# A change to a kernel

A Trainium2 kernel in raw Bass. Each change is traced through the code before it is run; then its result is given, and at the end why.

## The inputs

From the reference program:

~~~python
kernel_name = 'mk_gps_d1_gnn_r8_0a5db4'
~~~

The reference program's inputs, by name, type and shape:

~~~text
x: float32 [1250, 1024]
src: int32 [40000]
dst: int32 [40000]
L0_gnn_W_self0: float32 [1024, 1024]
L0_gnn_W_neigh0: float32 [1024, 1024]
L0_gnn_b0: float32 [1024]
L0_gnn_W_self1: float32 [1024, 1024]
L0_gnn_W_neigh1: float32 [1024, 1024]
L0_gnn_b1: float32 [1024]
L0_mix_Wq: float32 [1024, 1024]
L0_mix_Wk: float32 [1024, 1024]
L0_mix_Wv: float32 [1024, 1024]
L0_mix_proj: float32 [1024, 256]
L0_ffn_Wq: float32 [4, 1024, 1024]
L0_ffn_bq: float32 [4, 1024]
L0_ffn_Wk: float32 [4, 1024, 1024]
L0_ffn_bk: float32 [4, 1024]
L0_ffn_Wv: float32 [4, 1024, 1024]
L0_ffn_bv: float32 [4, 1024]
L0_ffn_Wg1: float32 [1024, 128]
L0_ffn_bg1: float32 [128]
L0_ffn_Wg2: float32 [128, 4]
L0_ffn_bg2: float32 [4]
L0_ffn_Wo: float32 [1024, 1024]
L0_ffn_bo: float32 [1024]
~~~

## The kernel

This version passes the check below. Parts that the changes do not touch are left out, as marked.

~~~python
import concourse.bass as bass
from concourse import mybir
from contextlib import ExitStack
class Count:
    def __init__(self):
        self.n, self.turn, self.per = 0, None, 0
    def add(self):
        self.n += 1
        return self.n if self.turn is None else self.turn * self.per + self.n
    def enter(self, turn, per):
        self.turn, self.per, self.start = turn, per, self.n
    def leave(self, turns):
        assert self.n - self.start == self.per, (self.n - self.start, self.per)
        self.turn, self.n = None, self.start + self.per * turns
def gps_layer_kernel(nc, x, src, dst, W_self0, W_neigh0, b0, W_self1, W_neigh1, b1,
                     mWq, mWk, mWv, proj, fWq, fbq, fWk, fbk, fWv, fbv, Wg1, bg1, Wg2, bg2,
                     Wo, bo, out, adj, base, y0hi, y0lo, s0T, x2d, qhi, qlo, khi, klo, vhi, vlo,
                     degrow):
    f32, f32r = mybir.dt.float32, mybir.dt.float32r
    bf16, f16, i32 = mybir.dt.bfloat16, mybir.dt.float16, mybir.dt.int32
    u32 = mybir.dt.uint32
    ALU, ACT, AX = mybir.AluOpType, mybir.ActivationFunctionType, mybir.AxisListType
    ds = bass.ds
    R, D = x.shape
    T = 125
    NT = R // T
    KB = D // 128
    E = src.shape[0]
    ET = E // T
    GE = 4
    NG = ET // GE
    RING = 4 * GE
    PF_ = proj.shape[1]
    PB = PF_ // 128
    DW = 32
    NW = -(-R // DW)
    AW = NW * DW
    KW = NT * DW
    NE = fWq.shape[0]
    H, HD = 16, 64
    WQ = 256
    NQ = D // WQ
    CH = [(0, 418), (418, 416), (834, 416)]
    CM = CH[0][1]
    HB = 4
    UN = 3 * NT
    LAG = 3
    SCORES_AT = [3 * t for t in range(NT)]
    ROWS_AT = [min(q + 3, UN - 1) for q in SCORES_AT]
    OUT_AT = [(4, 5, 7, 8, 10, 11), (4, 6, 7, 9, 10, 12), (5, 6, 8, 9, 10, 12)]
    OUT_STEPS = {}
# ... lines 52 to 54 left out
    MG = [(0, 4), (4, 8), (8, NT)]
    SCH = [(0, 512), (512, 512), (1024, R - 1024)]
    SCALE = 0.125
    FAST_MAX = 4096.0
    assert R == NT * T and E == ET * T and ET == NG * GE and NW % 2 == 0
    ctx = ExitStack()
    with ctx:
        def sb(name, shape, dt=f32):
            return ctx.enter_context(nc.sbuf_tensor(name, shape, dt))
        def sem(name):
            return ctx.enter_context(nc.semaphore(name))
# ... lines 66 to 69 left out
        deginv = sb("deginv", [T, NT])
# ... lines 71 to 76 left out
        qkvb = sb("qkvb", [128, 3 * KB])
# ... lines 78 to 83 left out
        wsel = sb("wsel", [128, 2])
# ... lines 85 to 87 left out
        ARENA = 208160
# ... lines 89 to 91 left out
        def at(name, shape, dt, offset):
            return nc.alloc_sbuf_tensor_at(name, shape, dt, offset=base_at + offset)
# ... lines 94 to 98 left out
        Wh = [at(f"Wh{i}", [128, KB, WQ], f32r, o + 8192 * i) for i in range(2)]
        Wl = [at(f"Wl{i}", [128, KB, WQ], f32r, o + 16384 + 8192 * i) for i in range(2)]
# ... lines 101 to 118 left out
        adjr = at("adjr", [T, NT, AW], f32r, G0)
# ... lines 120 to 126 left out
        L = G0 + 32768
# ... lines 128 to 154 left out
        deginvB = at("deginvB", [128, R], f32, 203136)
# ... lines 156 to 167 left out
        wst2 = at("wst2", [128, 2, 2, KB // 2, WQ], f32, G0)
        b3 = at("b3", [NE, 3, D], f32, V0)
        QK0 = [80000, 80000 + 20096, G0, G0 + 20096]
        KH = [at(f"KH{i}", [128, R], f32r, QK0[i]) for i in range(HB)]
        QS = [at(f"QS{i}", [128, R], f32r, QK0[i] + 5024) for i in range(HB)]
        KM = [at(f"KM{i}", [HD + 2, R], f32r, QK0[i] + 10048) for i in range(HB)]
        QM = [at(f"QM{i}", [HD + 2, R], f32r, QK0[i] + 15072) for i in range(HB)]
        VS = [at(f"VS{i}", [T, NT, 2 * HD], f32r, V0 + 5120 * i) for i in range(2)]
        VL = [at(f"VL{i}", [T, NT, HD], f32r, V0 + 10240 + 2560 * i) for i in range(2)]
        EX = [at(f"EX{i}", [T, CM], f32, V0 + 15360 + 1696 * i) for i in range(3)]
        EH = [at(f"EH{i}", [T, CM], f32r, V0 + 20448 + 1696 * i) for i in range(4)]
        EL = [at(f"EL{i}", [T, CM], f32r, V0 + 27232 + 1696 * i) for i in range(4)]
        RB = at("RB", [HD, CM], f32, V0 + 34016)
        OB = [at(f"OB{i}", [128, CM], f32, V0 + 35712 + 1696 * i) for i in range(2)]
        MB = at("MB", [T, 2, HD + 2], f32r, V0 + 39104)
# ... lines 183 to 185 left out
        ps = ctx.enter_context(nc.psum_tensor("ps", [128, 8 * 512], f32))
        def bank(i, p=128, n=512, c=0):
            return ps[0:p, 512 * i + c:512 * i + c + n]
# ... lines 189 to 192 left out
        N, HI, STORED = {}, {}, {}
# ... lines 194 to 203 left out
        END, ST_END = n, st
        ORDER = ["Mq", "Mk", "KV", "Y0", "S0", "Y1", "S1", "Q", "K", "V", "O"]
        SIZE = dict(zip(names, tiles))
        def slot_free(ph, u, i):
            k = ORDER.index(ph)
            before = 0 if k == 0 else N[ORDER[k - 1]] + SIZE[ORDER[k - 1]] * (3 + u) // 4
            same = N[ph] + SIZE[ph] * (1 + u) // 4
            if isinstance(i, int):
                return (before, same)[i]
            return i * (same - before) + before
# ... lines 214 to 217 left out
        WRDY = {k: 4 * i for i, k in enumerate(["Mq", "Mk", "Y0", "S0", "Y1", "S1", "Q", "K", "V", "O"])}
# ... lines 219 to 225 left out
        s_we = [sem(f"s_we{k}") for k in range(2)]
        s_wv = sem("s_wv")
        s_gp = sem("s_gp")
        s_whi = sem("s_whi")
        s_comb = sem("s_comb")
        s_wready = sem("s_wready")
# ... lines 232 to 244 left out
        s_winev = sem("s_winev")
# ... lines 246 to 248 left out
        s_dinv = sem("s_dinv")
        s_adj = sem("s_adj")
        s_row = sem("s_row")
# ... lines 252 to 280 left out
        s_x2 = [sem(f"s_x2{k}") for k in range(2)]
        s_x2n = sem("s_x2n")
        s_pool = sem("s_pool")
        s_gmm = sem("s_gmm")
        s_ghid = sem("s_ghid")
        s_gate = sem("s_gate")
# ... lines 287 to 306 left out
        def wait_apart(eng, sem_, value):
            eng.wait_ge(sem_, value)
            if not isinstance(value, int):
                eng.sem_inc(s_passed, 1)
        @block.sync
        def _(sp):
# ... lines 313 to 335 left out
            def store_cols(ph, outs, tb, per_quarter_blocks=2):
                with sp.Fori(0, 2) as i:
                    for j in range(12):
                        u, b, c = j // 6, j // 3 % 2, j % 3
                        c0, cn = CH[c]
                        slot = (N[ph] + j) % 4
                        sp.wait_ge(s_done, i * 12 + (4 + N[ph] + j + 1))
                        for o_, t_ in zip(outs, tb):
                            dst_ = o_[ds(i * 512 + (2 * u + b) * 128, 128), c0:c0 + cn]
                            sp.dma_start(dst_, t_[:, slot, 0:cn]).then_inc(s_st[slot], 16)
            def store_rows(ph, outs, tb):
                with sp.Fori(0, 2) as i:
                    for j in range(2 * NT):
                        u, t = j // NT, j % NT
                        slot = (N[ph] + j) % 4
                        sp.wait_ge(s_done, i * (2 * NT) + (4 + N[ph] + j + 1))
                        for o_, t_ in zip(outs, tb):
                            sp.dma_start(o_[t * T:(t + 1) * T, ds(i * 512 + u * WQ, WQ)], t_[0:T, slot, 0:WQ])\
                              .then_inc(s_st[slot], 16)
            def stored(ph_next):
                for k in range(4):
                    sp.wait_ge(s_st[k], STORED[ph_next])
            store_rows("Y0", [y0hi, y0lo], y0t)
            store_cols("S0", [s0T], [s0t])
            sp.wait_ge(s_winev, 2 + NW)
            sp.dma_start(adj.rearrange("(b p) d -> p b d", p=T), adjr[:, :, :].bitcast(f32)).then_inc(s_adj, 16)
            stored("HT")
            y0v = [a.rearrange("(s p) c -> p s c", p=T) for a in (y0hi, y0lo)]
            for blk in range(KB):
                if blk >= 2:
                    sp.wait_ge(s_acc, N["HT"] + 3 * (blk - 1))
                for a_, d_ in zip(y0v, (y0sh, y0sl)):
                    sp.dma_start(d_[blk % 2][:, :, :].bitcast(f32), a_[:, :, blk * 128:(blk + 1) * 128])\
                      .then_inc(s_y0[blk % 2], 16)
                for c, (c0, cn) in enumerate(CH):
                    m = 3 * blk + c
                    if m >= 2:
                        sp.wait_ge(s_zt, m - 1)
                    elif m == 0:
                        sp.wait_ge(s_deg, len(CH))
                    sp.dma_start(s0c[:, m % 2, 0:cn], s0T[blk * 128:(blk + 1) * 128, c0:c0 + cn])\
                      .then_inc(s_s0[m % 2], 16)
            sp.wait_ge(s_dinv, 3)
            sp.dma_start(degrow.rearrange("(a n) -> a n", a=1), deginvB[0:1, :]).then_inc(s_row, 16)
            sp.wait_ge(s_row, 16)
            with nc.allow_non_contiguous_dma(reason="one small column layout"):
                sp.dma_start(deginv[:, :], degrow.rearrange("(t p) -> p t", p=T)).then_inc(s_row, 16)
            store_rows("S1", [base], [bs])
            stored("X2")
            sp.wait_ge(s_acc, N["X2"])
            sp.wait_ge(s_adj, 16)
            adv = adj.rearrange("(b p) d -> p b d", p=T)
            for t in range(NT + 1):
                if t < NT:
                    if t >= 2:
                        sp.wait_ge(s_acc, N["X2"] + 2 * (t - 1))
                    sp.dma_start(adt[t % 2][:, :, :].bitcast(f32), adv[:, :, t * T:(t + 1) * T])\
                      .then_inc(s_at[t % 2], 16)
                    if t >= 2:
                        sp.wait_ge(s_done, 4 + N["X2"] + 2 * (t - 1))
                    sp.dma_start(b2[:, t % 2, :], base[t * T:(t + 1) * T, :]).then_inc(s_b2[t % 2], 16)
                if t >= 1:
                    sp.wait_ge(s_done, 4 + N["X2"] + 2 * t)
                    sp.dma_start(x2d[(t - 1) * T:t * T, :], x2s[:, (t - 1) % 2, :]).then_inc(s_x2[(t - 1) % 2], 16)
                if t == 0:
                    sp.dma_start(wg1[:, :, :], Wg1.rearrange("(k p) n -> p k n", p=128)).then_inc(s_gw, 16)
# ... lines 402 to 412 left out
            def load_qk(h):
                k, rows = h % HB, slice(h * HD, (h + 1) * HD)
                for d_, a_ in ((KH[k][0:HD], khi), (KH[k][HD:128], khi), (QS[k][0:HD], qhi), (QS[k][HD:128], qlo),
                               (KM[k][0:HD], klo), (QM[k][0:HD], qhi)):
                    sp.dma_start(d_.bitcast(f32), a_[rows, :]).then_inc(s_qk[k], 16)
            def load_v(h):
                k, cols = h % 2, slice(h * HD, (h + 1) * HD)
                for d_, a_ in ((VS[k][:, :, 0:HD], vhi), (VL[k][:, :, :], vlo)):
                    sp.dma_start(d_.bitcast(f32), a_.rearrange("(s p) c -> p s c", p=T)[:, :, cols])\
                      .then_inc(s_v[k], 16)
# ... lines 423 to 438 left out
            for k in range(4):
                sp.wait_ge(s_st[k], ST_END)
            sp.wait_ge(s_x2[0], 16 * (NT // 2))
            sp.wait_ge(s_x2[1], 16 * (NT // 2))
        @block.gpsimd
        def _(g):
# ... lines 445 to 452 left out
            g.iota(iot[:, :], pattern=[[1, KW]], base=0, channel_multiplier=0, **imp).then_inc(s_const, 1)
            g.iota(tk[:, :], pattern=[[KW, NW]], base=0, channel_multiplier=0, **imp).then_inc(s_const, 1)
            g.iota(iotw[:, :], pattern=[[1, NW]], base=0, channel_multiplier=0, **imp).then_inc(s_const, 1)
            g.iota(iot4[:, :], pattern=[[1, NE]], base=0, channel_multiplier=0, **imp).then_inc(s_const, 1)
            g.iota(pcol[:, 0:1], pattern=[[0, 1]], base=NG, channel_multiplier=-1, **imp).then_inc(s_const, 1)
            g.iota(pcol[:, 1:2], pattern=[[0, 1]], base=1, channel_multiplier=1, **imp).then_inc(s_const, 1)
            gp = [1]
            def split_half(w, u, kh, hi_value):
                g.tensor_copy(Wh[u][:, 4 * kh:4 * kh + 4, :], w).then_inc(s_gp, 1)
                g.wait_ge(s_gp, hi_value)
                g.tensor_sub(Wl[u][:, 4 * kh:4 * kh + 4, :], w, Wh[u][:, 4 * kh:4 * kh + 4, :].bitcast(f32))\
                 .then_inc(s_wready, 1)
            def cols_(i, u):
                c0 = i * 512 + u * WQ
                return slice(c0, c0 + WQ) if isinstance(i, int) else ds(c0, WQ)
            def quarters(ph, w, loads):
                wv = w.rearrange("(k p) n -> p k n", p=128)
                with g.Fori(0, 2) as i:
                    for u in range(2):
                        g.wait_ge(s_wready, i * 4 + (2 * (WRDY[ph] + u) + 2))
                        for kh in range(2):
                            g.dma_start(Wst[:, kh, :, :], wv[:, 4 * kh:4 * kh + 4, cols_(i, u)])\
# ... lines 475 to 481 left out
            def mix_load(q, kh):
                wv = (mWq, mWk)[q // 4].rearrange("(k p) n -> p k n", p=128)
                g.dma_start(Wst[:, kh, :, :], wv[:, 4 * kh:4 * kh + 4, cols_(q % 4 // 2, q % 2)]).then_inc(s_w[kh], 16)
            for kh in range(2):
                mix_load(0, kh)
            for q in range(8):
                for kh in range(2):
                    g.wait_ge(s_whi, 2 * q + kh + 1)
                    g.tensor_sub(Wl[q % 2][:, 4 * kh:4 * kh + 4, :], Wst[:, kh, :, :],
                                 Wh[q % 2][:, 4 * kh:4 * kh + 4, :].bitcast(f32)).then_inc(s_wready, 1)
                    if q < 7:
                        g.wait_ge(s_wready, 2 + 2 * q + kh + 1)
                        mix_load(q + 1, kh)
            for t in range(NT):
# ... lines 496 to 499 left out
            wst_rows = Wst[:, :, :, :].rearrange("p a b c -> p (a b c)").rearrange("p (e n) -> p e n", e=2)
            g.wait_ge(s_wready, 2 * WRDY["Y0"] + 2)
            for j in range(4):
                if j:
# ... lines 504 to 506 left out
            g.wait_ge(s_wt, 16)
            quarters("Y0", W_neigh0, 8)
            quarters("S0", W_self0, 12)
            quarters("Y1", W_neigh1, 16)
            quarters("S1", W_self1, 20)
            g.wait_ge(s_gate, 1)
            e1 = g.value_load(gidx[0:1, 0:1], min_val=0, max_val=NE - 1)
            e2 = g.value_load(gidx[0:1, 1:2], min_val=0, max_val=NE - 1)
            def expert_load(q, kh):
                wv = (fWq, fWk, fWv)[q // 4].rearrange("e (k p) n -> p e k n", p=128)
                for a, e in enumerate((e1, e2)):
                    g.dma_start(wst2[:, kh, a, :, :], wv[:, ds(e, 1), 4 * kh:4 * kh + 4, q % 4 * WQ:(q % 4 + 1) * WQ]
                                .rearrange("p e k n -> p (e k) n")).then_inc(s_we[kh], 16)
            for kh in range(2):
                expert_load(0, kh)
            for k in range(2):
                g.wait_ge(s_x2[k], 16 * (NT // 2))
            for q in range(12):
                for kh in range(2):
                    g.wait_ge(s_comb, 2 * q + kh + 1)
                    if kh == 0:
                        g.wait_ge(s_acc, slot_free("QKV"[q // 4], q % 2, q % 4 // 2))
                    gp[0] += 1
                    split_half(wst2[:, kh, 0, :, :], q % 2, kh, gp[0])
                    if q < 11:
                        g.wait_ge(s_wready, 2 * WRDY["Q"] + 2 + 2 * q + kh + 1)
                        expert_load(q + 1, kh)
            g.wait_ge(s_acc, N["O"])
            for k in range(4):
                g.wait_ge(s_st[k], STORED["O"])
            for k in range(HB):
                g.memset(KM[k][HD:HD + 2, :].bitcast(f32), 1.0).then_inc(s_fill, 1)
                g.wait_ge(s_fill, k + 1)
# ... lines 540 to 543 left out
            def odd_lows(i, hh):
                for q in range(UN):
                    n = hh * UN + q
                    if q % 2:
                        cn = CH[q // NT][1]
                        wait_apart(g, s_ex, i * (HB * UN) + (n + 1 + 2))
                        g.tensor_sub(EL[n % 4][:, 0:cn], EX[n % 3][:, 0:cn], EH[n % 4][:, 0:cn].bitcast(f32))\
                         .then_inc(s_el[1], 1)
# ... lines 552 to 559 left out
        def _(act):
# ... lines 561 to 563 left out
            def order(ins):
                ins.then_inc(s_act, 1)
                act.wait_ge(s_act, own.add())
            def highs(ph, loops, per, dst_of, bias_of=None, p=128, cols=None, slots=0, uses=0, after=None):
                with act.Fori(0, loops) as i:
                    for j in range(per):
                        slot = (N[ph] + j) % 4
                        n_ = cols(j)
                        wait_apart(act, s_acc, i * per + (N[ph] + j + 1))
                        if uses:
                            wait_apart(act, s_st[slot], i * (uses * per // 4) + (STORED[ph] + uses * (j // 4)))
                        b_ = bias_of(i, j) if bias_of else 0.0
                        act.activation(dst_of(i, j).bitcast(f32r) if uses else dst_of(i, j), bank(slot, p, n_),
                                       ACT.Identity if bias_of else ACT.Copy, bias=b_).then_inc(s_hi, 1)
                        if after:
                            after(i, j)
            def window_out(w, u):
                wait_apart(act, s_win, w + 1)
                act.copy(adjr[:, :, ds(w * DW, DW)].bitcast(f32),
                         bank(4 + u, T, KW).rearrange("p (b d) -> p b d", d=DW)).then_inc(s_winev, 1)
            def transposed_hi(t, m):
                for b in range(2):
                    act.wait_ge(s_T, m(b))
                    act.copy(XTh[:, 4 * b:4 * b + 4, t], bank(4 + b, 128, 4 * T).rearrange("p (k n) -> p k n", n=T))\
                       .then_inc(s_Thi, 1)
            def feature_exp(m, p, n_):
                act.wait_ge(s_elm, m + 1)
                act.activation(elm[0:p, m % 2, 0:n_], elm[0:p, m % 2, 0:n_], ACT.Exp).then_inc(s_ele, 1)
            def weights_hi(q):
                for kh in range(2):
                    act.wait_ge(s_w[kh], 16 * (q + 1))
                    if kh == 0 and q >= 2:
                        act.wait_ge(s_acc, 2 * (q - 1))
                    act.copy(Wh[q % 2][:, 4 * kh:4 * kh + 4, :], Wst[:, kh, :, :]).then_inc(s_whi, 1)
            weights_hi(0)
            weights_hi(1)
            for t in range(NT):
                if t < 8:
                    for j in range(2 * t, 2 * t + 2):
                        act.wait_ge(s_acc, j + 1)
                        act.copy((Mqh, Mkh)[j // 8][:, j % 8, :], bank(j % 4, 128, PF_)).then_inc(s_hi, 1)
                if t == 0:
                    act.wait_ge(s_bnd, 1)
# ... lines 607 to 609 left out
            for t in range(NT + 1):
                if t < NT:
                    act.wait_ge(s_xg, t + 1)
                    if t >= 2:
                        act.wait_ge(s_G, t - 1)
                    act.copy(xnh[t % 2][:, :], xn[:, t % 2, :]).then_inc(s_xh, 1)
                if t >= 1:
                    m = t - 1
                    feature_exp(m, T, PF_)
                    act.wait_ge(s_elf, m + 1)
                    if m >= 2:
                        act.wait_ge(s_G, m - 1)
                    act.copy(kph[:, m % 2, :], elf[0:T, m % 2, 0:PF_]).then_inc(s_elh, 1)
            act.wait_ge(s_acc, N["GT"] + 4)
            for j in range(4):
                act.copy(GTh[:, 2 * j:2 * j + 2, :].rearrange("p a n -> p (a n)"), bank(j)).then_inc(s_hi, 1)
            for j in range(PB * 3):
                c0, cn = CH[j % 3]
                feature_exp(NT + j, 128, cn)
                act.wait_ge(s_elf, NT + j + 1)
                act.copy(qph[:, j // 3, c0:c0 + cn], elf[:, (NT + j) % 2, 0:cn]).then_inc(s_elh, 1)
            for j in range(4):
                for b in range(4):
# ... lines 633 to 637 left out
                for b in range(PB):
                    m = PB * j + b
                    act.wait_ge(s_acc, N["KV"] + m + 1)
                    act.copy(kvh[:, b, j * WQ:(j + 1) * WQ], bank((N["KV"] + m) % 4, 128, WQ)).then_inc(s_hi, 1)
            for k in range(2):
                act.wait_ge(s_bt[k], 16 * NT)
            def y0_windows(i, j):
                if j in WIN_Y0:
                    k = WIN_Y0.index(j)
                    window_out(act.snap(i * len(WIN_Y0) + k), k % 2)
# ... lines 648 to 652 left out
            with act.Fori(0, 2) as i:
                for j in range(12):
                    slot, cn = (N["S0"] + j) % 4, CH[j % 3][1]
                    wait_apart(act, s_acc, i * 12 + (N["S0"] + j + 1))
                    wait_apart(act, s_st[slot], i * 48 + (STORED["S0"] + 16 * (j // 4)))
                    act.copy(s0t[:, slot, 0:cn], bank(slot, 128, cn)).then_inc(s_done, 1)
                    for k in WIN_S0[j]:
                        window_out(act.snap(i * NS0 + (2 * len(WIN_Y0) + k)), k % 2)
            for m in range(3 * KB):
                c0, cn = CH[m % 3]
                act.wait_ge(s_zt, m + 1)
                act.copy(XTh[:, m // 3, c0:c0 + cn], zt[:, m % 2, 0:cn]).then_inc(s_hh, 1)
            act.wait_ge(s_adj, 16)
            highs("Y1", 2, 2 * NT, lambda i, j: y1h[:, j % NT, ds(i * 512 + j // NT * WQ, WQ)], p=T, cols=lambda j: WQ)
            act.wait_ge(s_row, 32)
            with act.Fori(0, 2) as i:
                for j in range(2 * NT):
                    slot, u, t = (N["S1"] + j) % 4, j // NT, j % NT
                    act.wait_ge(s_st[slot], i * 80 + (STORED["S1"] + 16 * (j // 4)))
                    act.dma_start(bs[:, slot, :], base[t * T:(t + 1) * T, ds(i * 512 + u * WQ, WQ)])\
                       .then_inc(s_bs[slot], 16)
            for t in range(NT):
                transposed_hi(slice(t * T, (t + 1) * T), lambda b: 2 * (NT + t) + b + 1)
            act.wait_ge(s_gmm, 1)
            act.wait_ge(s_gw, 16 * 4)
            act.activation(hid[:, :], bank(6, 128, 1), ACT.Relu, bias=bg1c[:, 0:1]).then_inc(s_ghid, 1)
            act.wait_ge(s_pool, 2)
            act.activation(gate[:, 33:34], gate[:, 32:33], ACT.Exp).then_inc(s_ghid, 1)
            for k in range(2):
                act.wait_ge(s_x2[k], 16 * (NT // 2))
            for a, ph in enumerate(("Q", "K")):
                highs(ph, 2, 12, lambda i, j: ot2[0][:, (N[ph] + j) % 4, 0:CH[j % 3][1]],
                      bias_of=lambda i, j: qkvb[:, ds(i * 4 + (KB * a + j // 3), 1)], cols=lambda j: CH[j % 3][1], uses=32)
            highs("V", 2, 2 * NT, lambda i, j: ot2[0][0:T, (N["V"] + j) % 4, 0:WQ], p=T, cols=lambda j: WQ, uses=32)
            def maxima_rows(i, h1, grp):
                t0, t1 = MG[grp]
                act.wait_ge(s_mt, i * (HB * NT) + (h1 * NT + t1))
                act.copy(QM[h1 % HB][HD:HD + 2, t0 * T:t1 * T], ps[HD:HD + 2, 3584:3584 + (t1 - t0) * T])\
                   .then_inc(s_mr, 1)
            def output_hi(i, k):
                h, (c0, cn) = k // 3, CH[k % 3]
                rows = slice(HD * (h % 2), HD * (h % 2) + HD)
                blk = i * (HB // 2) + h // 2
                act.wait_ge(s_ob, i * (3 * HB) + (k + 1 + 2))
                act.activation(XTh[rows, ds(blk, 1), c0:c0 + cn].rearrange("p a n -> p (a n)"), OB[k % 2][rows, 0:cn],
                               ACT.Identity, bias=qkvb[rows, ds(blk + 2 * KB, 1)]).then_inc(s_ao, 1)
            def heads(i, last):
                for n in range(HB * UN):
# ... lines 701 to 733 left out
        def _(dve):
# ... lines 735 to 739 left out
            def order(ins):
                ins.then_inc(s_dve, 1)
                dve.wait_ge(s_dve, own.add())
            def flat(a):
                return a.rearrange("p a n -> p (a n)")
# ... lines 745 to 754 left out
            for b in range(2, NT):
                order(v_.scalar_tensor_tensor(bf_, sf, float(T * b), bf_, ALU.is_ge, ALU.add))
            v_.scalar_tensor_tensor(slf, bf_, -float(T), sf, ALU.mult, ALU.add).then_inc(s_idx, 1)
            order(v_.scalar_tensor_tensor(kf, bf_, float(DW), df, ALU.mult, ALU.add))
            v_.scalar_tensor_tensor(kf, hf, float(KW - DW), kf, ALU.mult, ALU.add).then_inc(s_idx, 1)
            order(v_.tensor_reduce(gmm[:, 0:1], hf, AX.X, ALU.min))
            order(v_.tensor_reduce(gmm[:, 1:2], hf, AX.X, ALU.max))
            order(v_.tensor_scalar(cond[:, 0, :], iotw[0:NG, :], gmm[:, 0:1], None, ALU.is_ge))
            order(v_.scalar_tensor_tensor(cond[:, 0, :], iotw[0:NG, :], gmm[:, 1:2], cond[:, 0, :], ALU.is_le, ALU.mult))
            v_.tensor_scalar(cond[:, 1, :], cond[:, 0, :], pcol[0:NG, 0:1], None, ALU.mult).then_inc(s_idx, 1)
            v_.tensor_scalar(cond[:, 2, :], cond[:, 0, :], pcol[0:NG, 1:2], None, ALU.mult).then_inc(s_idx, 1)
            dve.wait_ge(s_idxT, 1)
            v_.tensor_copy(slo[:, :].rearrange("e (p g) -> e g p", g=GE),
# ... lines 768 to 771 left out
            dve.wait_ge(s_idxT, 3)
            v_.tensor_reduce(bnd[:, 0:1], bank(6, NW, NG), AX.X, ALU.max).then_inc(s_idx, 1)
            v_.tensor_reduce(bnd[:, 1:2], bank(6, NW, NG, NG), AX.X, ALU.max).then_inc(s_idx, 1)
            dve.wait_ge(s_idxT, 4)
            order(v_.tensor_scalar(brow[:, 0, :], bank(7, 1, NW), -1.0, float(NG), ALU.mult, ALU.add))
# ... lines 777 to 784 left out
            def window_onehots(w):
# ... lines 786 to 802 left out
                dve.reg_add(tot, tot, cnt)
            def lows(ph, loops, per, hi_of, lo_of, bias_of=None, p=128, cols=None, before=None, own=None,
                     own_per=0):
                with dve.Fori(0, loops) as i:
# ... lines 807 to 821 left out
            def normalise(src_, dst_, done, keep=None):
                for c in range(2):
                    v_.bn_stats(st6[:, c, :], src_[:, 512 * c:512 * c + 512]).then_inc(s_dve, 1)
                    last = own.add()
                dve.wait_ge(s_dve, last)
                order(v_.bn_aggr(mv[:, 0:2], st6[:, :, :].rearrange("p a b -> p (a b)")))
                order(v_.tensor_scalar(mv[:, 2:3], mv[:, 1:2], 1e-5, None, ALU.add))
                order(v_.tensor_scalar(mv[:, 3:4].bitcast(i32), mv[:, 2:3].bitcast(i32), 1, None,
                                       ALU.logical_shift_right))
                order(v_.tensor_copy(mv[:, 4:5], mv[:, 3:4].bitcast(i32)))
                order(v_.tensor_scalar(mv[:, 4:5], mv[:, 4:5], float(0x1FC00000), None, ALU.add))
                order(v_.tensor_copy(mv[:, 3:4].bitcast(i32), mv[:, 4:5]))
                for _ in range(3):
                    order(v_.reciprocal(mv[:, 4:5], mv[:, 3:4]))
                    order(v_.scalar_tensor_tensor(mv[:, 4:5], mv[:, 4:5], mv[:, 2:3], mv[:, 3:4], ALU.mult, ALU.add))
                    order(v_.tensor_scalar(mv[:, 3:4], mv[:, 4:5], 0.5, None, ALU.mult))
                order(v_.reciprocal(mv[:, 5:6], mv[:, 3:4]))
                if keep is not None:
                    v_.tensor_copy(stat[:, keep, 0:1], mv[:, 0:1]).then_inc(s_dve, 1); own.add()
                    v_.tensor_copy(stat[:, keep, 1:2], mv[:, 5:6]).then_inc(s_dve, 1); own.add()
                v_.tensor_scalar(dst_, src_, mv[:, 0:1], mv[:, 5:6], ALU.subtract, ALU.mult).then_inc(done, 1)
            def transposed_lo(t, m, sums=None):
                for b in range(2):
                    dve.wait_ge(s_Thi, m(b))
                    a = bank(4 + b, 128, 4 * T).rearrange("p (k n) -> p k n", n=T)
                    if sums is not None:
                        v_.tensor_reduce(pooled[:, sums, 4 * b:4 * b + 4], a, AX.X, ALU.add).then_inc(s_dve, 1)
                        own.add()
                    v_.tensor_sub(XTl[:, 4 * b:4 * b + 4, t], a, XTh[:, 4 * b:4 * b + 4, t].bitcast(f32))\
                      .then_inc(s_Tlo, 1)
            def feature(m, a, p, n_, full, hi_, lo_):
                s = m % 2
                dve.wait_ge(*full)
                v_.tensor_scalar(elm[0:p, s, 0:n_], a, 0.0, None, ALU.min).then_inc(s_elm, 1)
                dve.wait_ge(s_ele, m + 1)
                ins = v_.scalar_tensor_tensor(elf[0:p, s, 0:n_], a, 0.0, elm[0:p, s, 0:n_], ALU.max, ALU.add)
                ins.then_inc(s_elf, 1)
                dve.wait_ge(s_elh, m + 1)
                v_.tensor_sub(lo_, elf[0:p, s, 0:n_], hi_.bitcast(f32)).then_inc(s_ell, 1)
# ... lines 861 to 863 left out
            def x_tile(t):
                dve.wait_ge(s_x[t % 2], 16 * (t // 2 + 1))
                if t >= 2:
                    dve.wait_ge(s_T, 2 * (t - 1))
                normalise(xs[:, t % 2, :], xn[:, t % 2, :], s_xn, keep=t)
# ... lines 869 to 879 left out
            for t in range(NT + 1):
                if t < NT:
# ... lines 882 to 886 left out
                    v_.tensor_scalar(xn[:, t % 2, :], xs[:, t % 2, :], stat[:, t, 0:1], stat[:, t, 1:2],
                                     ALU.subtract, ALU.mult).then_inc(s_xg, 1)
                if t >= 1:
                    m = t - 1
# ... lines 891 to 901 left out
            for j in range(4):
                for b in range(4):
                    dve.wait_ge(s_wthi, 4 * j + b + 1)
                    v_.tensor_sub(flat(Wl[j % 2][:, 2 * b:2 * b + 2, :]), bank(4 + b),
                                  flat(Wh[j % 2][:, 2 * b:2 * b + 2, :]).bitcast(f32)).then_inc(s_wtlo, 1)
                for b in range(PB):
                    m = PB * j + b
# ... lines 909 to 912 left out
            for t in range(NT):
# ... lines 914 to 918 left out
                for c in range(2):
# ... lines 920 to 923 left out
                    v_.scalar_tensor_tensor(bt2[:, c, :], bank(m % 4, T, 512), zcol[:, 1:2],
                                            xr[:, t % 2, 512 * c:512 * c + 512], ALU.mult, ALU.add).then_inc(s_done, 1)
            def y0_windows(i, j):
                if j + 2 in WIN_Y0:
                    window_onehots(dve.snap(i * len(WIN_Y0) + WIN_Y0.index(j + 2)))
# ... lines 929 to 931 left out
            def column_sums(c0, n_):
                v_.tensor_reduce(degp[:, ds(c0, n_)], adjr[:, :, ds(c0, n_)].bitcast(f32).rearrange("p b d -> p d b"),
                                 AX.X, ALU.add).then_inc(s_degp, 1)
            dve.wait_ge(s_winev, 2 + 2 * len(WIN_Y0) - 1)
            column_sums(0, DW * (2 * len(WIN_Y0) - 1))
            with dve.Fori(0, 2) as i:
                for k in range(NS0):
                    w = dve.snap(i * NS0 + (2 * len(WIN_Y0) + k))
                    window_onehots(w)
                    dve.wait_ge(s_winev, i * NS0 + (2 + 2 * len(WIN_Y0) + k))
                    column_sums(dve.snap(i * (NS0 * DW) + (2 * len(WIN_Y0) + k - 1) * DW), DW)
            dve.wait_ge(s_winev, 2 + NW)
            column_sums((NW - 1) * DW, R - (NW - 1) * DW)
            for c, (c0, cn) in enumerate(CH):
# ... lines 946 to 953 left out
            for c0, cn in CH:
                v_.reciprocal(deginvB[:, c0:c0 + cn], deginvB[:, c0:c0 + cn]).then_inc(s_dinv, 1)
            for m in range(3 * KB):
                c0, cn = CH[m % 3]
                z = zt[:, m % 2, 0:cn]
                if m < 3:
                    dve.wait_ge(s_dinv, m + 1)
                dve.wait_ge(s_acc, N["HT"] + m + 1)
                order(v_.tensor_mul(z, bank((N["HT"] + m) % 4, 128, cn), deginvB[:, c0:c0 + cn]))
# ... lines 963 to 969 left out
            with dve.Fori(0, 2) as i:
                for j in range(2 * NT):
# ... lines 972 to 974 left out
                    v_.tensor_add(bs[:, slot, :], bank(slot, T, WQ), bs[:, slot, :]).then_inc(s_done, 1)
            dve.wait_ge(s_row, 32)
            for t in range(NT + 1):
                if t < NT:
                    s = t % 2
                    dve.wait_ge(s_b2[s], 16 * (t // 2 + 1))
                    if t >= 2:
                        dve.wait_ge(s_x2[s], 16 * (t // 2))
                        dve.wait_ge(s_T, 2 * (NT + t - 1))
                    for c in range(2):
                        m = N["X2"] + 2 * t + c
                        dve.wait_ge(s_acc, m + 1)
                        v_.scalar_tensor_tensor(x2s[:, s, 512 * c:512 * c + 512], bank(m % 4, T, 512), deginv[:, t:t + 1],
                                                b2[:, s, 512 * c:512 * c + 512], ALU.mult, ALU.add).then_inc(s_done, 1)
                    dve.wait_ge(s_done, 4 + N["X2"] + 2 * t + 2)
                    normalise(x2s[:, s, :], x2n[:, s, :], s_x2n)
                if t >= 1:
                    transposed_lo(slice((t - 1) * T, t * T), lambda b: 2 * (NT + t - 1) + b + 1, sums=t - 1)
            dve.wait_ge(s_dve, own.n)
            order(v_.tensor_reduce(pool8[:, :], pooled[:, :, :].rearrange("p t k -> p k t"), AX.X, ALU.add))
            v_.tensor_scalar(pool8[:, :], pool8[:, :], 1.0 / R, None, ALU.mult).then_inc(s_pool, 1)
            order(v_.memset(gate[:, :], -3.0e38))
            dve.wait_ge(s_gw, 16 * 4)
            dve.wait_ge(s_gmm, 2)
            order(v_.tensor_add(gate[:, 0:NE], bank(7, 1, NE), bgr[:, 0:NE]))
            order(v_.max(gate[:, 8:16], gate[:, 0:8]))
            order(v_.max_index(gidx[:, :], gate[:, 8:16], gate[:, 0:8]))
            order(v_.tensor_copy(gidxf[:, :], gidx[:, :]))
            v_.tensor_sub(gate[:, 32:33], gate[:, 9:10], gate[:, 8:9]).then_inc(s_pool, 1)
            dve.wait_ge(s_ghid, 2)
            order(v_.tensor_scalar(gate[:, 34:35], gate[:, 33:34], 1.0, None, ALU.add))
            order(v_.reciprocal(gate[:, 40:41], gate[:, 34:35]))
            order(v_.tensor_mul(gate[:, 41:42], gate[:, 33:34], gate[:, 40:41]))
            for e in range(2):
                order(v_.tensor_scalar(gate[:, 44 + 4 * e:48 + 4 * e], iot4[:, :], gidxf[:, e:e + 1],
                                       gate[:, 40 + e:41 + e], ALU.is_equal, ALU.mult))
            v_.tensor_add(gate[:, 52:56], gate[:, 44:48], gate[:, 48:52]).then_inc(s_pool, 1)
            dve.wait_ge(s_gmm, 3)
            order(v_.tensor_copy(w4[:, :], bank(6, NE, 128)))
            v_.tensor_copy(wsel[:, :], bank(7, 128, 2)).then_inc(s_gate, 1)
            dve.wait_ge(s_gmm, 4)
            v_.tensor_copy(qkvb[:, :], bank(6, 128, 3 * KB)).then_inc(s_gate, 1)
            def combine(q4, kh, q):
                sa, sb_ = wst2[:, kh, 0, :, :], wst2[:, kh, 1, :, :]
                dve.wait_ge(s_we[kh], q4 * 32 + 32 * (q + 1))
                order(v_.tensor_scalar(sa, sa, wsel[:, 0:1], None, ALU.mult))
                v_.scalar_tensor_tensor(sa, sb_, wsel[:, 1:2], sa, ALU.mult, ALU.add).then_inc(s_comb, 1)
            dve.wait_ge(s_gate, 1)
            for kh in range(2):
                combine(0, kh, 0)
            for a, ph in enumerate(("Q", "K")):
                def next_quarter(i, j):
                    if j % 6 in (1, 2):
                        combine(i * 2, j % 6 - 1, 4 * a + j // 6 + 1)
                lows(ph, 2, 12, lambda i, j: ot2[0][:, (N[ph] + j) % 4, 0:CH[j % 3][1]],
                     lambda i, j: ot2[1][:, (N[ph] + j) % 4, 0:CH[j % 3][1]].bitcast(f32r),
                     bias_of=lambda i, j: qkvb[:, ds(i * 4 + (KB * a + j // 3), 1)], cols=lambda j: CH[j % 3][1],
                     before=next_quarter, own=own, own_per=4)
            for q in range(4):
                for t in range(NT):
                    if t in (1, 2) and q < 3:
                        combine(0, t - 1, 8 + q + 1)
                    j = q * NT + t
                    slot = (N["V"] + j) % 4
                    dve.wait_ge(s_hi, HI["V"] + j + 1)
                    v_.tensor_sub(ot2[1][0:T, slot, 0:WQ].bitcast(f32r), bank(slot, T, WQ), ot2[0][0:T, slot, 0:WQ])\
                      .then_inc(s_done, 1)
            def maxima(i, m, first_bank=0):
                n = i * (HB * NT) + m
                dve.wait_ge(s_s, n + 1)
                v_.tensor_reduce(att_m[:, m % 2:m % 2 + 1], ps[0:T, 512 * first_bank:512 * first_bank + R], AX.X, ALU.max)\
                  .then_inc(s_mx, 1)
                dve.wait_ge(s_mx, n + 1)
                if m >= 2:
                    dve.wait_ge(s_mt, n - 1)
                order(v_.tensor_scalar(MB[:, m % 2, HD:HD + 1], att_m[:, m % 2:m % 2 + 1], -1.0, None, ALU.mult))
                v_.scalar_tensor_tensor(MB[:, m % 2, HD + 1:HD + 2], att_m[:, m % 2:m % 2 + 1], -1.0,
                                        MB[:, m % 2, HD:HD + 1].bitcast(f32), ALU.mult, ALU.subtract).then_inc(s_mb, 1)
            def output(i, k, part):
                h, cn = k // 3, CH[k % 3][1]
                rows = slice(HD * (h % 2), HD * (h % 2) + HD)
                if part == 0:
                    dve.wait_ge(s_pv, i * (HB * UN) + (NT * (k + 1) + 4))
                if part < 3:
                    a, b = cn * part // 3, cn * (part + 1) // 3
                    order(v_.reciprocal(RB[:, a:b], ps[HD:128, 2560 + 512 * (k % 2) + a:2560 + 512 * (k % 2) + b]))
                    return
                v_.tensor_mul(OB[k % 2][rows, 0:cn], bank(5 + k % 2, HD, cn), RB[:, 0:cn]).then_inc(s_ob, 1)
            def output_lo(i, k):
                h, (c0, cn) = k // 3, CH[k % 3]
                rows = slice(HD * (h % 2), HD * (h % 2) + HD)
                blk = i * (HB // 2) + h // 2
                dve.wait_ge(s_ao, i * (3 * HB) + (k + 1))
                v_.scalar_tensor_tensor(XTl[rows, ds(blk, 1), c0:c0 + cn].rearrange("p a n -> p (a n)"),
                                        OB[k % 2][rows, 0:cn], qkvb[rows, ds(blk + 2 * KB, 1)],
                                        XTh[rows, ds(blk, 1), c0:c0 + cn].rearrange("p a n -> p (a n)").bitcast(f32),
                                        ALU.add, ALU.subtract).then_inc(s_aol, 1)
            def outputs(i, n):
                for k, part in OUT_STEPS.get(n, []):
                    if part < 4:
                        output(i, k, part)
                    elif part == 5:
                        output_lo(i, k)
# ... lines 1078 to 1110 left out
        def _(pe):
# ... lines 1112 to 1115 left out
            def three(dst_, ah, al, bh, bl, start, stop):
                mm(dst_, ah, bh, start=start, stop=False)
                mm(dst_, ah, bl, start=False, stop=False)
                return mm(dst_, al, bh, start=False, stop=stop)
            def wait_weights(i, ph, u):
                pe.wait_ge(s_wready, i * 4 + (2 * (WRDY[ph] + u + 1) + 2))
            def weights_stationary(ph, bh, bl, chunks, after=None):
                per = 4 * len(chunks)
                with pe.Fori(0, 2) as i:
                    for u in range(2):
                        wait_weights(i, ph, u)
                        for b in range(2):
                            for c, (c0, cn) in enumerate(chunks):
# ... lines 1129 to 1136 left out
                                if after:
                                    after(i, j)
            def weights_moving(ph, ah, al, rows, count, after=None):
                per = 2 * count
                with pe.Fori(0, 2) as i:
# ... lines 1142 to 1184 left out
            def transposes(src_, sem_):
                for b in range(2):
                    for k in range(4):
                        c0 = (4 * b + k) * 128
                        ins = tr(bank(4 + b, 128, T, k * T), src_[:, c0:c0 + 128], ident[0:T, 0:T])
                    ins.then_inc(sem_, 1)
# ... lines 1191 to 1286 left out
            def y0_windows(i, j):
                if j in WIN_Y0:
                    k = WIN_Y0.index(j)
                    window(pe.snap(i * len(WIN_Y0) + k), k % 2)
            weights_moving("Y0", XTh, XTl, T, NT, after=y0_windows)
            def s0_windows(i, j):
                for k in WIN_S0[j]:
                    window(pe.snap(i * NS0 + (2 * len(WIN_Y0) + k)), k % 2)
# ... lines 1295 to 1301 left out
            def counts_product(dst_, ys, a, exact_first):
                n_s = len(ys)
                for s_i in range(n_s):
                    yh, yl, ad = ys[s_i]
                    for part, y_ in enumerate((yh, yl)):
                        y_, ad_ = (y_, ad) if exact_first else (y_.bitcast(f32), ad.bitcast(f32))
                        l_, r_ = (y_, ad_) if a else (ad_, y_)
                        ins = mm(dst_, l_, r_, start=s_i == 0 and part == 0, stop=s_i == n_s - 1 and part == 1)
                return ins
            def aggregate_cols(fast):
                for blk in range(KB):
                    for c, (c0, cn) in enumerate(CH):
                        m = 3 * blk + c
                        if c == 0:
                            pe.wait_ge(s_y0[blk % 2], 32 * (blk // 2 + 1))
                        pe.wait_ge(s_done, N["HT"] + m + 1)
                        ins = counts_product(bank((N["HT"] + m) % 4, 128, cn),
                                             [(y0sh[blk % 2][:, s, :], y0sl[blk % 2][:, s, :], adjr[:, s, c0:c0 + cn])
                                              for s in range(NT)], True, fast)
                        ins.then_inc(s_acc, 1)
# ... lines 1322 to 1371 left out
            def query_scores(i, m, first_bank=0):
                n, t, k = i * (HB * NT) + m, m % NT, m // NT % HB
                if m:
                    if first_bank == 0 or m >= 2:
                        pe.wait_ge(s_mx, n if m >= NT else m - 1)
                if t == 0:
                    pe.wait_ge(s_qk[k], i * 96 + 96 * (m // NT // HB + 1))
                for c0, cn in SCH:
                    dst_ = ps[0:T, 512 * first_bank + c0:512 * first_bank + c0 + cn]
                    mm(dst_, QS[k][:, t * T:(t + 1) * T], KH[k][:, c0:c0 + cn], start=True, stop=False)
                    ins = mm(dst_, QS[k][0:HD, t * T:(t + 1) * T], KM[k][0:HD, c0:c0 + cn], start=False, stop=True)
                ins.then_inc(s_s, 1)
            def maxima_row(i, m):
                t = m % NT
                grp = [t in range(a, b) for a, b in MG].index(True)
                pe.wait_ge(s_mb, i * (HB * NT) + (m + 1))
                if t == MG[grp][0] and m:
                    pe.wait_ge(s_mr, i * (3 * HB) + (m // NT * 3 + grp))
                tr(bank(7, HD + 2, T, (t - MG[grp][0]) * T), MB[:, m % 2, :].bitcast(f32), ident[0:T, 0:T])\
                    .then_inc(s_mt, 1)
            def key_scores(i, n):
                k, q = n // UN, n % UN
                (c0, cn), j = CH[q // NT], q % NT
                keys = slice(j * T, (j + 1) * T)
                if q == 0:
                    pe.wait_ge(s_mr, i * (3 * HB) + 3 * (k + 1))
                pe.wait_ge(s_ex, i * (HB * UN) + (n + 1))
                mm(bank(3 + n % 2, T, cn), KH[k][:, keys], QS[k][:, c0:c0 + cn], start=True, stop=False)
                mm(bank(3 + n % 2, T, cn), KM[k][:, keys], QM[k][:, c0:c0 + cn], start=False, stop=True)\
                    .then_inc(s_sc, 1)
# ... lines 1402 to 1419 left out
            def heads(i, last):
                for n in range(HB * UN + LAG):
                    h, q = n // UN, n % UN
                    ahead = not (last and h == HB - 1) and n < HB * UN
                    if q in SCORES_AT and ahead:
                        query_scores(i, (h + 1) * NT + SCORES_AT.index(q))
                    if n < HB * UN:
                        key_scores(i, n)
                    if n >= LAG:
                        values(i, n - LAG, last)
                    if q in ROWS_AT and ahead:
                        maxima_row(i, (h + 1) * NT + ROWS_AT.index(q))
# ... lines 1432 to 1443 left out
_INS = ['x', 'src', 'dst', 'L0_gnn_W_self0', 'L0_gnn_W_neigh0', 'L0_gnn_b0', 'L0_gnn_W_self1', 'L0_gnn_W_neigh1',
# ... lines 1445 to 1447 left out
_OUTS = [((1250, 1024), 'float32')]
_SCRATCH = [("adj", (1250, 1280)), ("base", (1250, 1024)), ("y0hi", (1250, 1024)), ("y0lo", (1250, 1024)),
# ... lines 1450 to 1452 left out
def kernel(**inputs):
# ... lines 1454 to 1459 left out
    for name in _INS:
        a = _np.ascontiguousarray(inputs[name])
        arrays[f"in_{name}_dram"] = a
        args.append(nc.dram_tensor(f"in_{name}_dram", a.shape, _mybir.dt.from_np(a.dtype), kind="ExternalInput").ap())
    for i, (shape, dtype) in enumerate(_OUTS):
        dt = _mybir.dt.from_np(_np.dtype(dtype))
        args.append(nc.dram_tensor(f"out_{i}_dram", shape, dt, kind="ExternalOutput").ap())
    for name, shape in _SCRATCH:
        args.append(nc.dram_tensor(f"scratch_{name}", shape, _mybir.dt.float32, kind="Internal").ap())
# ... lines 1469 to 1473 left out
~~~

## The check

Each version is built for the chip and then run in the instruction-level simulator with its race detector on. The run must end, and the outputs must be finite and agree with the reference within bounds. A version can fail by a data race, a semaphore race, a deadlock, NaN or inf, wrong values, a read of memory that it has not written, or a refusal by the build. The simulator fills memory that was never written with NaN and refuses most reads of bytes that still belong to an earlier tile.

## Change 1, to the kernel above

~~~diff
--- before.py
+++ after.py
@@ -357,8 +357,6 @@
                     sp.wait_ge(s_st[k], STORED[ph_next])
             store_rows("Y0", [y0hi, y0lo], y0t)
             store_cols("S0", [s0T], [s0t])
-            sp.wait_ge(s_winev, 2 + NW)
-            sp.dma_start(adj.rearrange("(b p) d -> p b d", p=T), adjr[:, :, :].bitcast(f32)).then_inc(s_adj, 16)
             stored("HT")
             y0v = [a.rearrange("(s p) c -> p s c", p=T) for a in (y0hi, y0lo)]
             for blk in range(KB):
@@ -375,11 +373,13 @@
                         sp.wait_ge(s_deg, len(CH))
                     sp.dma_start(s0c[:, m % 2, 0:cn], s0T[blk * 128:(blk + 1) * 128, c0:c0 + cn])\
                       .then_inc(s_s0[m % 2], 16)
-            sp.wait_ge(s_dinv, 3)
-            sp.dma_start(degrow.rearrange("(a n) -> a n", a=1), deginvB[0:1, :]).then_inc(s_row, 16)
-            sp.wait_ge(s_row, 16)
-            with nc.allow_non_contiguous_dma(reason="one small column layout"):
-                sp.dma_start(deginv[:, :], degrow.rearrange("(t p) -> p t", p=T)).then_inc(s_row, 16)
+                if blk == 1:
+                    sp.dma_start(adj.rearrange("(b p) d -> p b d", p=T), adjr[:, :, :].bitcast(f32)).then_inc(s_adj, 16)
+                    sp.wait_ge(s_dinv, 3)
+                sp.dma_start(degrow.rearrange("(a n) -> a n", a=1), deginvB[0:1, :]).then_inc(s_row, 16)
+                sp.wait_ge(s_row, 16)
+                with nc.allow_non_contiguous_dma(reason="one small column layout"):
+                    sp.dma_start(deginv[:, :], degrow.rearrange("(t p) -> p t", p=T)).then_inc(s_row, 16)
             store_rows("S1", [base], [bs])
             stored("X2")
             sp.wait_ge(s_acc, N["X2"])
@@ -519,9 +519,10 @@
                                 .rearrange("p e k n -> p (e k) n")).then_inc(s_we[kh], 16)
             for kh in range(2):
                 expert_load(0, kh)
-            for k in range(2):
-                g.wait_ge(s_x2[k], 16 * (NT // 2))
-            for q in range(12):
+            for kh in range(2):
+                g.wait_ge(s_wready, 2 * WRDY["Q"] + 2 + kh + 1)
+                expert_load(1, kh)
+            for q in range(1, 12):
                 for kh in range(2):
                     g.wait_ge(s_comb, 2 * q + kh + 1)
                     if kh == 0:
@@ -680,6 +681,9 @@
             act.activation(gate[:, 33:34], gate[:, 32:33], ACT.Exp).then_inc(s_ghid, 1)
             for k in range(2):
                 act.wait_ge(s_x2[k], 16 * (NT // 2))
+            for kh in range(2):
+                act.wait_ge(s_comb, kh + 1)
+                act.copy(Wh[0][:, 4 * kh:4 * kh + 4, :], wst2[:, kh, 0, :, :]).then_inc(s_whi, 1)
             for a, ph in enumerate(("Q", "K")):
                 highs(ph, 2, 12, lambda i, j: ot2[0][:, (N[ph] + j) % 4, 0:CH[j % 3][1]],
                       bias_of=lambda i, j: qkvb[:, ds(i * 4 + (KB * a + j // 3), 1)], cols=lambda j: CH[j % 3][1], uses=32)
@@ -990,6 +994,11 @@
                     normalise(x2s[:, s, :], x2n[:, s, :], s_x2n)
                 if t >= 1:
                     transposed_lo(slice((t - 1) * T, t * T), lambda b: 2 * (NT + t - 1) + b + 1, sums=t - 1)
+            def combine(q4, kh, q):
+                sa, sb_ = wst2[:, kh, 0, :, :], wst2[:, kh, 1, :, :]
+                dve.wait_ge(s_we[kh], q4 * 32 + 32 * (q + 1))
+                order(v_.tensor_scalar(sa, sa, wsel[:, 0:1], None, ALU.mult))
+                v_.scalar_tensor_tensor(sa, sb_, wsel[:, 1:2], sa, ALU.mult, ALU.add).then_inc(s_comb, 1)
             dve.wait_ge(s_dve, own.n)
             order(v_.tensor_reduce(pool8[:, :], pooled[:, :, :].rearrange("p t k -> p k t"), AX.X, ALU.add))
             v_.tensor_scalar(pool8[:, :], pool8[:, :], 1.0 / R, None, ALU.mult).then_inc(s_pool, 1)
@@ -1012,16 +1021,15 @@
             dve.wait_ge(s_gmm, 3)
             order(v_.tensor_copy(w4[:, :], bank(6, NE, 128)))
             v_.tensor_copy(wsel[:, :], bank(7, 128, 2)).then_inc(s_gate, 1)
-            dve.wait_ge(s_gmm, 4)
-            v_.tensor_copy(qkvb[:, :], bank(6, 128, 3 * KB)).then_inc(s_gate, 1)
-            def combine(q4, kh, q):
-                sa, sb_ = wst2[:, kh, 0, :, :], wst2[:, kh, 1, :, :]
-                dve.wait_ge(s_we[kh], q4 * 32 + 32 * (q + 1))
-                order(v_.tensor_scalar(sa, sa, wsel[:, 0:1], None, ALU.mult))
-                v_.scalar_tensor_tensor(sa, sb_, wsel[:, 1:2], sa, ALU.mult, ALU.add).then_inc(s_comb, 1)
             dve.wait_ge(s_gate, 1)
             for kh in range(2):
                 combine(0, kh, 0)
+            for kh in range(2):
+                dve.wait_ge(s_whi, 16 + kh + 1)
+                v_.tensor_sub(Wl[0][:, 4 * kh:4 * kh + 4, :], wst2[:, kh, 0, :, :],
+                              Wh[0][:, 4 * kh:4 * kh + 4, :].bitcast(f32)).then_inc(s_wready, 1)
+            dve.wait_ge(s_gmm, 4)
+            v_.tensor_copy(qkvb[:, :], bank(6, 128, 3 * KB)).then_inc(s_gate, 1)
             for a, ph in enumerate(("Q", "K")):
                 def next_quarter(i, j):
                     if j % 6 in (1, 2):
~~~

### Trace

**Step 1: the hunks.**
1. SP, after `store_cols("S0", ...)`: the wait `sp.wait_ge(s_winev, 2 + NW)` and the store of `adjr` to `adj` (`s_adj`) are removed.
2. SP, HT load loop: for `blk == 1` the `adj` store and `sp.wait_ge(s_dinv, 3)` are added. The `degrow` store, `sp.wait_ge(s_row, 16)` and the `deginv` load now stand at the indentation of the loop body. Buffers: `adjr`, `deginvB`, `degrow`, `deginv`. Semaphores: `s_adj`, `s_dinv`, `s_row`.
3. Pool: the `s_x2` waits go. `expert_load(1, kh)` follows a wait on `s_wready`. The split loop starts at q = 1. Buffer: `wst2`.
4. Activation: two copies write `Wh[0]` from `wst2` after `s_comb`, and increment `s_whi`.
5. Vector: `combine` is defined earlier.
6. Vector: the q = 0 subtractions write `Wl[0]` after `s_whi` and increment `s_wready`. The `qkvb` copy moves behind them.

**Step 2: is `adjr` complete when stored?** The removed wait was on `s_winev` at `2 + NW`. In the new place, blk 0 has already run `sp.wait_ge(s_deg, len(CH))` at m = 0. Before the degree work, Vector executes `dve.wait_ge(s_winev, 2 + NW)` and then the last `column_sums`. The lines that increment `s_deg` are left out. Blk 0 also waits for `s_zt` at 1 when m = 2, and blk 1 waits for 2, 3 and 4 at m = 3, 4 and 5. The `zt` products stand after the `s_winev` wait in Vector's stream. `adjr` is therefore complete by the time blk 1 stores it. Activation still waits for `s_adj` 16 before `highs("Y1", ...)`, and SP waits for it before loading `adt`. This move closes on those waits.

**Step 3: how often does the `degrow` group run?** KB = 1024 // 128 = 8. Only the `adj` store and the `s_dinv` wait are under `if blk == 1:`. The line `sp.dma_start(degrow..., deginvB[0:1, :])` is at the level of that `if`, inside `for blk in range(KB)`. It therefore runs for blk 0 to 7: eight stores of `degrow` and eight loads of `deginv`, with `s_row` ending at 16 * 16 = 256.

**Step 4: blk 0, is `deginvB` ready?** The wait `s_dinv >= 3` is skipped. SP has waited `s_deg >= 3` at m = 0 and `s_zt >= 1` at m = 2. Vector issues all three reciprocals over `deginvB` before the m = 0 product, but for m = 0 it waits only for `s_dinv` 1. Whether the third reciprocal is complete when `s_zt` reaches 1 rests on Vector's order of execution. The values are probably final, since the queue is strict FIFO. This access is doubtful and is not needed for the finding that follows.

**Step 5: `s_row` and the DRAM row, by hand.**
- Blk 0: the `degrow` store adds 16, the wait for 16 is met by that store alone, and then the `deginv` load is issued. That load will bring `s_row` to 32, and SP does not wait for it.
- Blk 1: the y0 loads are issued. The `s_zt` waits 2, 3 and 4 pass, as does `s_dinv` 3. The next command writes all of `degrow`. The blk 0 load reads `degrow`, and nothing has waited for its increment. None of `s_zt`, `s_dinv` or `s_y0` comes from that load.
- Then `sp.wait_ge(s_row, 16)` passes at once, because the value has been at least 16 since blk 0. The blk 1 `deginv` load reads `degrow` while the blk 1 store may still be writing it.
- Blk 4: the same wait for 16 is again already met, so the pair has no ordering either. The `s_acc` wait at 3 * (blk - 1) concerns matmuls.
- Blk 7: the same again, and the load's completion is still not awaited.

Does the queue order these transfers? The Trainium skill, on DMA, says that two DMAs through one engine or queue are not ordered for a write followed by a read, and that the completion semaphore is the ordering available. Issue order on SP does not close it. Store and load on `degrow` are unordered accesses.

**Step 6: what follows for readers of `deginv`.** Vector reaches `dve.wait_ge(s_row, 32)` before X2 and reads `deginv[:, t:t + 1]`. The value 32 is now passed during the HT loop, so this wait says nothing of loads 2 to 8. Increments of the blk 0 load and the blk 1 store can both contribute to 32, so the wait is also ambiguous. Activation's `act.wait_ge(s_row, 32)` has the same weakness. These are later effects. The values rewritten are the same each time, so wrong numbers are not the likely first symptom.

**Step 7: can blk 0 hang?** `s_zt` 1 needs the y0 and s0 loads for m = 0, both issued before the wait. Blk 1 waits for `s_dinv` 3 from reciprocals that precede all products. No cycle shows here.

**Step 8: Pool's expert splits.** The startup loop gives `s_whi` 16 increments (8 quarters times 2). The new copies give 17 and 18, matching `dve.wait_ge(s_whi, 16 + kh + 1)`. Vector's subtractions bring `s_wready` to `2 * WRDY["Q"] + 2 + kh + 1`, which is the value Pool awaits before `expert_load(1, kh)`. Both readers of `wst2[:, kh]` are finished then: Activation's through `s_whi`, Vector's through `s_wready`. At q = 1 Pool awaits `s_comb` 3 and 4, which `next_quarter` supplies. Its later reload value is `+ 2 + 2 + kh + 1`. `gp` starts its expert increments one quarter later, and the matching `s_gp` increments are likewise absent, so the counts agree.

**Step 9: is `Wh[0]` free?** The removed `slot_free("Q", 0, 0)` wait covered three quarters of S1. Activation now waits for `s_x2` 80 on both slots, and X2 comes after S1's matmuls on PE. Vector's `Wl[0]` write is behind `s_whi` 17, so it inherits that wait. Pool's `Wh[1]` writes keep their own `s_acc` wait. The operands are SBUF tensors with matching [128, 4, 256] shapes, which are legal for both engines.

**Step 10: `wsel` and `qkvb`.** `dve.wait_ge(s_gate, 1)` still precedes `combine`, so `wsel` is written. The `qkvb` copy now depends on Activation's copies, which depend on `s_x2` and `s_comb`. Neither depends on `qkvb` in the printed lines. PE's gate waits are left out and are not guessed at.

**Step 11: weighing.** The weight-split change closes in the printed lines, and so does the `adj` move. The repeated `degrow`/`deginv` group does not: from blk 1 on, every store and load of the pair lacks an order on any schedule, because the wait value stays at 16. The ambiguous wait on `s_row` at 32 is a second fault, met by its consumers later than the blk 1 store. The forecast is a data race on the `degrow` scratch row, with `deginv` or `deginvB` as further sites.

Verdict before the run: it fails with a data race (chance of passing: 3 in 100).

### Result

The version failed with a data race.

~~~text
RaceCondition: Single-core race (core 0)
READ(scratch_degrow) without proper synchronization with prior op WRITE(scratch_degrow) that updates s_row to 48, but this READ only waited on s_row >= 16. Both are SDMA packets (numbered per (queue, engine) ring, over the whole run, in the order their producers registered them): prior is packets on HWDGE queue of SP (qSPDynamicHW) engines 0 (#172 on engine 0); current is packets on HWDGE queue of SP (qSPDynamicHW) engines 0,1,2,3,4 (#173 on engine 0): the two DMAs spray these bytes over their engines differently (or the simulator does not know which engine moves which byte of one of them, as  [cut]
Prior Instruction I-600 :  SP DMACopy wait:S[s_dinv]>=3 out=[dt.float32@scratch_degrow_set:[[1250, 1], [1, 1250]]] in=[dt.float32@deginvB_112_set:[[1250, 1], [1, 1250]]] queue=qSPDynamicHW mode=Copy oob_is_err=True cce_op=AluOpType.bypass single_packet=False ant_dge_precooked=True  update:S[s_row]+=16
Current Instruction I-602 :  SP DMACopy wait:S[s_row]>=16 out=[dt.float32@deginv_set:[[10, 125], [1, 10], [1, 1]]] in=[dt.float32@scratch_degrow_set:[[1, 125], [125, 10], [1, 1]]] queue=qSPDynamicHW mode=Copy oob_is_err=True cce_op=AluOpType.bypass single_packet=False ant_dge_precooked=True  update:S[s_row]+=16
~~~

## Trying a fix

Step 5: store I-600 (`s_dinv` 3, blk 1) brings `s_row` to 48; load I-602 waited 16. The message is cut. The pair must run once, under `if blk == 1:`. The moved `qkvb` copy also lost its printed order before Activation's bias reads; a wait on `s_gate` supplies it.

~~~diff
--- before.py
+++ after.py
@@ -377,8 +377,8 @@
                     sp.dma_start(adj.rearrange("(b p) d -> p b d", p=T), adjr[:, :, :].bitcast(f32)).then_inc(s_adj, 16)
                     sp.wait_ge(s_dinv, 3)
-                sp.dma_start(degrow.rearrange("(a n) -> a n", a=1), deginvB[0:1, :]).then_inc(s_row, 16)
-                sp.wait_ge(s_row, 16)
-                with nc.allow_non_contiguous_dma(reason="one small column layout"):
-                    sp.dma_start(deginv[:, :], degrow.rearrange("(t p) -> p t", p=T)).then_inc(s_row, 16)
+                    sp.dma_start(degrow.rearrange("(a n) -> a n", a=1), deginvB[0:1, :]).then_inc(s_row, 16)
+                    sp.wait_ge(s_row, 16)
+                    with nc.allow_non_contiguous_dma(reason="one small column layout"):
+                        sp.dma_start(deginv[:, :], degrow.rearrange("(t p) -> p t", p=T)).then_inc(s_row, 16)
             store_rows("S1", [base], [bs])
             stored("X2")
@@ -685,4 +685,5 @@
                 act.wait_ge(s_comb, kh + 1)
                 act.copy(Wh[0][:, 4 * kh:4 * kh + 4, :], wst2[:, kh, 0, :, :]).then_inc(s_whi, 1)
+            act.wait_ge(s_gate, 2)
             for a, ph in enumerate(("Q", "K")):
                 highs(ph, 2, 12, lambda i, j: ot2[0][:, (N[ph] + j) % 4, 0:CH[j % 3][1]],
~~~

One store and one load bring `s_row` to 16 and then 32, so every wait on it is exact, and `s_dinv` 3 now guards the only store. `s_gate` reaches 2 from two Vector copies; the second needs `s_whi` 18, which Activation issues before its new wait, so no cycle shows. The remaining risk is in left-out lines: PE's gate waits, and buffers that share bytes with the early expert load. A pass is likely. Chance of passing: 83 in 100.

The patched version passed the check.

The pass confirms the first hunk: one store and one load of the pair cure the fault. "must run once" is too strong: each trip could also wait for the full count of its store and then of its load, with the consumers' 32 raised (not run). The `s_gate` hunk was not tested alone; its need rests on left-out PE waits, a guess. Moving the `qkvb` copy back before the subtractions would also serve. Nothing of the change is given up; the patched version was not run on a chip.

## Why change 1 failed

The Trainium skill's page on DMA gives the rule: a shared queue does not order a read after an earlier write; the full completion count does. Before the change the pair stood after the loop and ran once, so each count proved one transfer.

A chip lacks the order too, but each repeat should write the same bytes if `deginvB` was final in blk 0, so stale and fresh data may agree. The last store's read of `deginvB` is proved complete by no printed `s_row` wait, and later users of those bytes are left out. Harm is therefore unclear (not run).

The trace in hindsight. Steps 3 and 5 decided it, and both hold on the pair that the message names.

Step 5 put the blk 1 store against the blk 0 load first; the message names the blk 1 store and the blk 1 load, the step's next pair. That first pair, and Step 11's "every store and load of the pair lacks an order", are too wide: within one ring a later write does come after an earlier read, so on engine 0 the blk 1 store follows the blk 0 load's read. For the load's packets on other engines, SP's `s_zt` wait for 4 at m = 5 needs the m = 3 product, and PE awaits blk 1's y0 loads in `s_y0[1]` before it. If those loads, of 125 rows each like the `deginv` load, use the same engines, their writes follow its reads and the whole pair is ordered.

Step 4's doubt about `deginvB` was not the first report; the patched version waits for `s_dinv` 3 and does not have it. Step 6's ambiguous 32 is also gone, since the only two increments make 32.

Step 10 asked what the `qkvb` copy waits for, but not whether its readers still wait for it. Step 11's claim that the weight split closes in the printed lines is therefore too strong: Vector's subtractions now release PE ahead of that copy, and no printed wait in the failing version orders Activation's bias reads behind it. Left-out PE waits may do so. The pass of the patched version supports steps 8 and 9 in the simulator only.

To carry over. When a DMA chain with a constant semaphore wait moves into a loop, check by indentation which lines the condition covers, and count the semaphore in the second trip: a constant already reached proves nothing about that trip's transfers.
